# A change to a kernel

A Trainium2 kernel in raw Bass. Each change is traced through the code before it is run; then its result is given, and at the end why.

## The inputs

From the reference program:

~~~python
kernel_name = 'mk_cond_resid_d2_seqx_r4_0dcb30'
~~~

The reference program's inputs, by name, type and shape:

~~~text
x: float32 [2, 1024, 256]
cond_1024: float32 [2, 256]
L0_cond_Wx: float32 [256, 1024]
L0_cond_Wh: float32 [256, 1024]
L0_cond_b: float32 [1024]
L1_cond_weight: float32 [256, 256]
~~~

## The kernel

This version passes the check below.

~~~python
import concourse.bass as bass
from concourse import mybir
from contextlib import ExitStack
P = 128
EPS = 1e-8
F32 = mybir.dt.float32
ACT = mybir.ActivationFunctionType
ALU = mybir.AluOpType
def build(nc, x, cond, Wx, Wh, b, w, out):
    B, SEQ, D = x.shape
    K = D // P
    G = 4
    Q = P // G
    T = 8
    ROWS = T * B
    SETS = 2
    NB = 8
    BODY = NB * T
    R = BODY
    NBODY = SEQ // BODY
    I_, F_, O_, G_ = range(G)
    NU, NF = 3 * B, 2 * B
    NT = NU + NF + B
    SEL = ([(3 * bb + 1, G_, bb) for bb in range(B)] + [(3 * bb + 2, I_, bb) for bb in range(B)]
           + [(NU + 2 * bb + 1, F_, bb) for bb in range(B)] + [(NU + NF + bb, O_, bb) for bb in range(B)])
    C0 = 3
    CELL_COLS = 16
    SCAN1_OUT = slice(C0, C0 + 2 * NU - 1, 2)
    SCAN2_IN = slice(C0 + 1, C0 + 1 + 3 * NF - 2, 3)
    CELL_IN = slice(C0 + 1, C0 + 1 + 6 * B - 5, 6)
    XSTEP = 1
    YSTEPS = list(range(2, 8))
    YDONE = YSTEPS[-1] + 1
    PRODUCTS = 2
    HEAD = 64
    PIECE = 64
    PIECES = P // PIECE
    HC = 2 * K
    ctx = ExitStack()
    with ctx:
        def sb(name, shape):
            return ctx.enter_context(nc.sbuf_tensor(name, shape, F32))
        def sem(name):
            return ctx.enter_context(nc.semaphore(name))
        wx_sb = sb("wx_sb", [P, K, G * D])
        wh_sb = sb("wh_sb", [P, K, G * D])
        bias_sb = sb("bias_sb", [P, G * D])
        ones = sb("ones", [P, Q])
        ident = sb("ident", [P, P])
        sel = sb("sel", [P, T, NT])
        xin = sb("xin", [P, D])
        xT = sb("xT", [P, K, SEQ + R, B])
        xblk = sb("xblk", [P, SETS, K, T, B])
        hst = sb("hst", [P, SETS, K, T * (Q + B)])
        xh = sb("xh", [P, K, B, R])
        gates = sb("gates", [P, K, P])
        scan1_add = sb("scan1_add", [P, NU])
        cell = sb("cell", [P, K, CELL_COLS])
        warmed = sb("warmed", [P, 1])
        tanhc = sb("tanhc", [P, K, B])
        condT = sb("condT", [P, K, B])
        ysq = sb("ysq", [P, K, B])
        yscale = sb("yscale", [P, K, B])
        w_sb = sb("w_sb", [P, K, D])
        wsq = sb("wsq", [P, K, D])
        demod = sb("demod", [P, B, D])
        wmod = sb("wmod", [P, B, K, D])
        ores = sb("ores", [P, NBODY + 1, D])
        pA = [[ctx.enter_context(nc.psum_tensor(f"pA{s}{j}", [P, 512], F32)) for j in range(K)] for s in range(SETS)]
        pT = [ctx.enter_context(nc.psum_tensor(f"pT{j}", [P, 512], F32)) for j in range(K)]
        pX = [ctx.enter_context(nc.psum_tensor(f"pX{s}", [P, 512], F32)) for s in range(2)]
        x_loaded, cond_loaded, w_loaded, wx_loaded, wh_loaded, bias_loaded, out_written = (sem(n) for n in (
            "x_loaded", "cond_loaded", "w_loaded", "wx_loaded", "wh_loaded", "bias_loaded", "out_written"))
        buffers_zeroed, ident_zeroed, ident_ready, operands_ready = (sem(n) for n in (
            "buffers_zeroed", "ident_zeroed", "ident_ready", "operands_ready"))
        ys_ready, squares_ready, demod_summed, demod_added, demod_rooted, demod_ready, wmod_ready = (sem(n) for n in (
            "ys_ready", "squares_ready", "demod_summed", "demod_added", "demod_rooted", "demod_ready", "wmod_ready"))
        x_transposed, xT_ready, xblk_ready, block_filled = (sem(n) for n in (
            "x_transposed", "xT_ready", "xblk_ready", "block_filled"))
        xh_ready, result_summed, result_ready = (sem(n) for n in ("xh_ready", "result_summed", "result_ready"))
        sums_ready = [sem(f"sums_ready{j}") for j in range(K)]
        sigmoids_ready = [sem(f"sigmoids_ready{j}") for j in range(K)]
        gates_transposed = [sem(f"gates_transposed{j}") for j in range(K)]
        u_ready = [sem(f"u_ready{j}") for j in range(K)]
        cell_ready = [sem(f"cell_ready{j}") for j in range(K)]
        cells_kept = sem("cells_kept")
        tanh_ready = [sem(f"tanh_ready{j}") for j in range(K)]
        h_ready = [sem(f"h_ready{j}") for j in range(K)]
        block = ctx.enter_context(nc.Block())
        def chunk(q, j):
            return slice(q * D + j * P, q * D + (j + 1) * P)
        def hcols(ls, j):
            blk, t = divmod(ls, T)
            return hst[:, blk % SETS, j, (Q + B) * t:(Q + B) * t + B]
        @block.sync
        def _(sp):
            def load(body):
                for bb in range(B):
                    sp.dma_start(xin[bb * R:(bb + 1) * R, :], x[bb, bass.ds(body * R, R), :]).then_inc(x_loaded, 16)
            def store(body):
                for bb in range(B):
                    sp.dma_start(out[bb, bass.ds(body * R, R), :],
                                 ores[bb * R:(bb + 1) * R, bass.ds(body + 1, 1), :].rearrange("p o d -> p (o d)")
                                 ).then_inc(out_written, 16)
            load(0)
            sp.dma_start(w_sb[:, :, :], w.rearrange("(k p) o -> p k o", p=P)).then_inc(w_loaded, 16)
            sp.dma_start(wx_sb[:, :, :], Wx.rearrange("(k p) g -> p k g", p=P)).then_inc(wx_loaded, 16)
            for body in (1, 2):
                sp.wait_ge(x_transposed, K * body)
                load(body)
            with sp.Fori(1, NBODY - 2) as it:
                sp.wait_ge(x_transposed, it * K + 2 * K)
                load(it + 2)
                sp.wait_ge(result_ready, it + 1)
                store(it - 1)
            sp.wait_ge(x_transposed, NBODY * K)
            load(NBODY - 1)
            for body in range(NBODY - 3, NBODY):
                sp.wait_ge(result_ready, body + 2)
                store(body)
            sp.wait_ge(out_written, 16 * B * NBODY)
        @block.gpsimd
        def _(pool):
            pool.memset(ident[:, :], 0.0).then_inc(ident_zeroed, 1)
            pool.wait_ge(ident_zeroed, 1)
            pool.affine_select(out=ident[:, :], in_=ident[:, :], compare_op=ALU.not_equal, fill=1.0,
                               base=0, pattern=[[-1, P]], channel_multiplier=1).then_inc(ident_ready, 1)
            for n in range(HC):
                pool.memset(xh[:, n // 2, :, n % 2 * (R // 2):(n % 2 + 1) * (R // 2)], 0.0).then_inc(xh_ready, 1)
            pool.wait_ge(xT_ready, K)
            pool.tensor_copy(xblk[:, 0, :, :, :], xT[:, :, 0:T, :]).then_inc(xblk_ready, 1)
            with pool.Fori(0, NBODY) as it:
                for n in range(NB):
                    st = n % SETS
                    blk = it * NB + n
                    pool.wait_ge(block_filled, blk + 1)
                    pool.wait_ge(xh_ready, blk * HC + HC)
                    if n == NB - 1:
                        pool.wait_ge(xT_ready, it * K + 2 * K)
                    pool.tensor_copy(xblk[:, 1 - st, :, :, :],
                                     xT[:, :, bass.ds((it * NB + (n + 1)) * T, T), :]).then_inc(xblk_ready, 1)
                    for j in range(K):
                        pool.wait_ge(h_ready[j], (it * NB + (n + 1)) * T + 1)
                    if n == 0:
                        pool.wait_ge(result_summed, it + 1)
                    for j in range(K):
                        diag = [hst[:, m, j, :].rearrange("p (t c) -> p t c", c=Q + B)[:, :, 0:B] for m in range(SETS)]
                        xhj = xh[:, j, :, n * T:(n + 1) * T].rearrange("p b t -> p t b")
                        pool.tensor_tensor(xhj[:, 0:T - 1, :], xblk[:, st, j, 0:T - 1, :],
                                           diag[st][:, 1:T, :], ALU.add).then_inc(xh_ready, 1)
                        pool.tensor_tensor(xhj[:, T - 1:T, :], xblk[:, st, j, T - 1:T, :],
                                           diag[1 - st][:, 0:1, :], ALU.add).then_inc(xh_ready, 1)
        @block.scalar
        def _(act):
            for bb in range(B):
                act.dma_start(condT[:, :, bb], cond[bb, :].rearrange("(k p) -> p k", p=P),
                              allow_slow_non_contiguous=True).then_inc(cond_loaded, 16)
            act.wait_ge(buffers_zeroed, 1)
            act.dma_start(bias_sb[0:1, :], b.rearrange("(a n) -> a n", a=1)).then_inc(bias_loaded, 16)
            act.dma_start(wh_sb[:, :, :], Wh.rearrange("(k p) g -> p k g", p=P)).then_inc(wh_loaded, 16)
            act.wait_ge(demod_added, 1)
            act.activation(demod[:, :, :], demod[:, :, :], ACT.Sqrt).then_inc(demod_rooted, 1)
            act.activation(warmed[:, :], ones[:, 0:1], ACT.Sigmoid)
            def result(slot):
                act.wait_ge(result_summed, slot + 1)
                act.activation(ores[:, bass.ds(slot, 1), :].rearrange("p o d -> p (o d)"), pX[0][:, 0:D],
                               ACT.Copy).then_inc(result_ready, 1)
            with act.Fori(0, NBODY) as it:
                i = it * BODY
                for ls in range(BODY):
                    st, t = divmod(ls, T)
                    st %= SETS
                    for j in range(K):
                        act.wait_ge(sums_ready[j], i + (ls + 1))
                        for lo in range(0, P, PIECE):
                            act.activation(gates[:, j, lo:lo + PIECE], pA[st][j][:, lo:lo + PIECE],
                                           ACT.Sigmoid).then_inc(sigmoids_ready[j], 1)
                    for j in range(K):
                        act.wait_ge(cell_ready[j], i + (ls + 1))
                        act.activation(tanhc[:, j, :], pT[j][:, NT + 1:NT + NF:2], ACT.Tanh,
                                       scale=2.0).then_inc(tanh_ready[j], 1)
                    if ls == YDONE:
                        result(it)
            result(NBODY)
        @block.tensor
        def _(pe):
            def transposes(k):
                pe.transpose(pX[1][:, k * P:(k + 1) * P], xin[:, k * P:(k + 1) * P], ident[:, :]).then_inc(x_transposed, 1)
            pe.wait_ge(ident_ready, 1)
            pe.wait_ge(x_loaded, 16 * B)
            for k in range(K):
                transposes(k)
            pe.wait_ge(squares_ready, 1)
            for bb in range(B):
                for k in range(K):
                    last = pe.matmul(pX[0][:, bb * D:(bb + 1) * D], ysq[:, k, bb:bb + 1].broadcast_to([P, P]), wsq[:, k, :],
                                     start=(k == 0), stop=(k == K - 1))
            last.then_inc(demod_summed, 1)
            def filler(bank):
                pe.matmul(pX[bank][0:Q, 3 * P:4 * P], ones[:, :], wh_sb[:, 0, 0:P], start=True, stop=True)
            def fill(st, j, part):
                for q in range(G):
                    if part == 0:
                        last = pe.matmul(pA[st][j][q * Q:(q + 1) * Q, 0:P], ones[:, :], bias_sb[:, chunk(q, j)],
                                         start=True, stop=False, skip_group_check=True)
                    else:
                        last = pe.matmul(pA[st][j][q * Q:q * Q + ROWS, 0:P], xblk[:, st, part - 1, :, :],
                                         wx_sb[:, part - 1, chunk(q, j)], start=False, stop=False, skip_group_check=True)
                return last
            FILLS = [(j, part) for j in range(K) for part in range(1 + K)]
            def rec(st, t, j, k, lo=0, hi=P):
                M = B * (t + 1)
                for q in range(G):
                    last = pe.matmul(pA[st][j][q * Q:q * Q + M, lo:hi], hst[:, st, k, Q * t:Q * t + M],
                                     wh_sb[:, k, q * D + j * P + lo:q * D + j * P + hi],
                                     start=False, stop=True, skip_group_check=True)
                return last
            pe.wait_ge(operands_ready, 4)
            pe.wait_ge(xblk_ready, 1)
            for j, part in FILLS:
                last = fill(0, j, part)
            last.then_inc(block_filled, 1)
            for _ in range(24):
                filler(1)
            LAYER = ([(k, wmod, lo) for k in range(K) for lo in range(0, D, P)] + [(k, ident, k * P) for k in range(K)])
            def layer(n):
                k, what, lo = LAYER[n]
                for bb in range(B):
                    rhs = ident[:, :] if what is ident else wmod[:, bb, k, lo:lo + P]
                    last = pe.matmul(pX[0][bb * R:(bb + 1) * R, lo:lo + P], xh[:, k, bb, :], rhs, start=(n == 0),
                                     stop=(n == len(LAYER) - 1), skip_group_check=True)
                if n == len(LAYER) - 1:
                    last.then_inc(result_summed, 1)
            with pe.Fori(0, NBODY) as it:
                i = it * BODY
                for ls in range(BODY):
                    blk, t = divmod(ls, T)
                    st = blk % SETS
                    pe.wait_ge(h_ready[0], i + (ls + 1))
                    rec(st, t, 0, 0)
                    rec(st, t, 1, 0, 0, HEAD)
                    pe.wait_ge(h_ready[1], i + (ls + 1))
                    rec(st, t, 0, 1).then_inc(sums_ready[0], 1)
                    rec(st, t, 1, 0, HEAD, P)
                    pe.wait_ge(cells_kept, i + (ls + 1))
                    rec(st, t, 1, 1).then_inc(sums_ready[1], 1)
                    for j in range(K):
                        for n in range(PIECES):
                            lo = n * PIECE
                            pe.wait_ge(sigmoids_ready[j], (i + ls) * PIECES + (n + 1))
                            last = pe.matmul(pT[j][lo:lo + PIECE, 0:NT], gates[:, j, lo:lo + PIECE], sel[:, t, :],
                                             start=True, stop=True)
                        last.then_inc(gates_transposed[j], 1)
                    work = 0
                    n = t - (T - len(FILLS))
                    if n >= 0:
                        work = 1
                        if n == 0:
                            pe.wait_ge(xblk_ready, it * NB + (blk + 2))
                        last = fill(1 - st, *FILLS[n])
                        if n == len(FILLS) - 1:
                            last.then_inc(block_filled, 1)
                    if ls == XSTEP:
                        pe.wait_ge(x_loaded, it * (16 * B) + 2 * 16 * B)
                        for k in range(K):
                            transposes(k)
                    if ls in YSTEPS:
                        work += 1
                        if ls == YSTEPS[0]:
                            pe.wait_ge(xh_ready, it * (NB * HC) + HC)
                        layer(YSTEPS.index(ls))
                    for _ in range(PRODUCTS - work):
                        filler(0 if ls < YSTEPS[0] else 1)
            pe.wait_ge(xh_ready, (NBODY * NB + 1) * HC)
            for n in range(len(LAYER)):
                layer(n)
        @block.vector
        def _(dve):
            dve.memset(bias_sb[:, :], 0.0).then_inc(buffers_zeroed, 1)
            dve.memset(ones[:, :], 1.0).then_inc(operands_ready, 1)
            dve.memset(hst[:, :, :, :], 0.0).then_inc(buffers_zeroed, 1)
            dve.memset(sel[:, :, :], 0.0).then_inc(buffers_zeroed, 1)
            dve.memset(cell[:, :, :], 0.0).then_inc(buffers_zeroed, 1)
            dve.memset(scan1_add[:, :], 0.0).then_inc(buffers_zeroed, 1)
            dve.wait_ge(buffers_zeroed, 5)
            dve.memset(scan1_add[:, 0:NU:3], 1.0)
            dve.memset(scan1_add[:, 1:NU:3], -0.5)
            dve.wait_ge(ident_ready, 1)
            for n, q, bb in SEL:
                dve.tensor_copy(sel[:, :, n], ident[:, q * Q + bb:q * Q + ROWS:B])
            def untangle(k, row):
                dve.wait_ge(x_transposed, row // R * K + K)
                dve.tensor_copy(xT[:, k, bass.ds(row, R), :].rearrange("p t b -> p b t"),
                                pX[1][:, k * P:(k + 1) * P].rearrange("p (b t) -> p b t", b=B)).then_inc(xT_ready, 1)
            for k in range(K):
                untangle(k, 0)
            dve.wait_ge(cond_loaded, 16 * B)
            dve.tensor_scalar(yscale[:, :, :], condT[:, :, :], 1.0 / D ** 0.5, None, ALU.mult).then_inc(ys_ready, 1)
            dve.wait_ge(ys_ready, 1)
            dve.tensor_tensor(ysq[:, :, :], yscale[:, :, :], yscale[:, :, :], ALU.mult)
            dve.wait_ge(w_loaded, 16)
            dve.tensor_tensor(wsq[:, :, :], w_sb[:, :, :], w_sb[:, :, :], ALU.mult).then_inc(squares_ready, 1)
            g_cols = slice(G_ * D, (G_ + 1) * D)
            dve.wait_ge(bias_loaded, 16)
            dve.tensor_scalar(bias_sb[:, g_cols], bias_sb[:, g_cols], 2.0, None, ALU.mult).then_inc(operands_ready, 1)
            dve.wait_ge(wx_loaded, 16)
            dve.tensor_scalar(wx_sb[:, :, g_cols], wx_sb[:, :, g_cols], 2.0, None, ALU.mult).then_inc(operands_ready, 1)
            dve.wait_ge(wh_loaded, 16)
            dve.tensor_scalar(wh_sb[:, :, g_cols], wh_sb[:, :, g_cols], 2.0, None, ALU.mult).then_inc(operands_ready, 1)
            dve.wait_ge(demod_summed, 1)
            dve.tensor_scalar(demod[:, :, :], pX[0][:, :].rearrange("p (b d) -> p b d", b=B), EPS, None,
                              ALU.add).then_inc(demod_added, 1)
            dve.wait_ge(demod_rooted, 1)
            dve.reciprocal(demod[:, :, :], demod[:, :, :]).then_inc(demod_ready, 1)
            dve.wait_ge(demod_ready, 1)
            for bb in range(B):
                for k in range(K):
                    dve.scalar_tensor_tensor(out=wmod[:, bb, k, :], in0=w_sb[:, k, :], scalar=yscale[:, k, bb:bb + 1],
                                             in1=demod[:, bb, :], op0=ALU.mult, op1=ALU.mult).then_inc(wmod_ready, 1)
            dve.wait_ge(wmod_ready, B * K)
            dve.memset(tanhc[:, :, :], 0.0).then_inc(cells_kept, 1)
            for j in range(K):
                dve.tensor_copy(hcols(0, j), condT[:, j, :]).then_inc(h_ready[j], 1)
            with dve.Fori(0, NBODY) as it:
                i = it * BODY
                for ls in range(BODY):
                    blk, t = divmod(ls, T)
                    if t == T - 1:
                        dve.wait_ge(xh_ready, it * (NB * HC) + (blk + 1) * HC)
                    for step, j in (("u", 0), ("cell", 0), ("u", 1), ("h", 0), ("cell", 1), ("keep", 0), ("h", 1),
                                    ("keep", 1)):
                        if step == "u":
                            dve.wait_ge(gates_transposed[j], i + (ls + 1))
                            dve.tensor_tensor_scan(cell[:, j, SCAN1_OUT], pT[j][:, 0:NU], scan1_add[:, :], 0.0,
                                                   ALU.mult, ALU.add).then_inc(u_ready[j], 1)
                        elif step == "cell":
                            dve.wait_ge(u_ready[j], i + (ls + 1))
                            dve.tensor_tensor_scan(pT[j][:, NT:NT + NF], pT[j][:, NU:NU + NF],
                                                   cell[:, j, SCAN2_IN], 0.0, ALU.mult, ALU.add).then_inc(cell_ready[j], 1)
                        elif step == "keep":
                            dve.wait_ge(cell_ready[j], i + (ls + 1))
                            keep = dve.tensor_copy(cell[:, j, CELL_IN], pT[j][:, NT + 1:NT + NF:2])
                            if j == K - 1:
                                keep.then_inc(cells_kept, 1)
                        else:
                            dve.wait_ge(tanh_ready[j], i + (ls + 1))
                            dve.tensor_tensor(hcols(ls + 1, j), tanhc[:, j, :], pT[j][:, NU + NF:NT],
                                              ALU.mult).then_inc(h_ready[j], 1)
                    if ls == XSTEP + 1:
                        for k in range(K):
                            untangle(k, (it + 1) * R)
_INS = ['x', 'cond_1024', 'L0_cond_Wx', 'L0_cond_Wh', 'L0_cond_b', 'L1_cond_weight']
_OUTS = [((2, 1024, 256), 'float32')]
def kernel(**inputs):
    import numpy as _np
    import concourse.bacc as _bacc
    from concourse import mybir as _mybir
    from concourse.bass_utils import run_bass_kernel_spmd as _run
    nc = _bacc.Bacc("TRN2", target_bir_lowering=False, num_devices=1)
    arrays, args = {}, []
    for name in _INS:
        a = _np.ascontiguousarray(inputs[name])
        arrays[f"in_{name}_dram"] = a
        args.append(nc.dram_tensor(f"in_{name}_dram", a.shape, _mybir.dt.from_np(a.dtype), kind="ExternalInput").ap())
    for i, (shape, dtype) in enumerate(_OUTS):
        dt = _mybir.dt.from_np(_np.dtype(dtype))
        args.append(nc.dram_tensor(f"out_{i}_dram", shape, dt, kind="ExternalOutput").ap())
    build(nc, *args)
    r = _run(nc, [arrays], core_ids=[0])
    got = tuple(r.results[0][f"out_{i}_dram"] for i in range(len(_OUTS)))
    return got[0]
~~~

## The check

Each version is built for the chip and then run in the instruction-level simulator with its race detector on. The run must end, and the outputs must be finite and agree with the reference within bounds. A version can fail by a data race, a semaphore race, a deadlock, NaN or inf, wrong values, a read of memory that it has not written, or a refusal by the build. The simulator fills memory that was never written with NaN and refuses most reads of bytes that still belong to an earlier tile. The race detector takes semaphore waits and drains, with what follows from them, as order. Queue order serves between TensorE's matmuls and transposes, except in the row-tile case below; on another engine it does not order a compute instruction's write after an earlier compute instruction's read, whatever the distance. It also counts as data races, when nothing orders them, two engines on one PSUM bank and 32-partition quadrant, reads included; two matmuls from different row tiles of one tiling mode into one bank and quadrant; and two Pool instructions in which different Q7 cores both read or both write the same 16 partitions, the cores being counted from each operand's start partition. A wait on an engine's compute instruction covers its earlier compute instructions. Most reads of SBUF or PSUM bytes last written under another tensor's name are refused, padding included.

## Change 1, to the kernel above

~~~diff
--- before.py
+++ after.py
@@ -27,7 +27,7 @@
     CELL_COLS = 16
     SCAN1_OUT = slice(C0, C0 + 2 * NU - 1, 2)
     SCAN2_IN = slice(C0 + 1, C0 + 1 + 3 * NF - 2, 3)
-    CELL_IN = slice(C0 + 1, C0 + 1 + 6 * B - 5, 6)
+    SCAN2_OUT = slice(C0 - 2, C0 - 2 + 3 * NF - 2, 3)
     XSTEP = 1
     YSTEPS = list(range(2, 8))
     YDONE = YSTEPS[-1] + 1
@@ -55,7 +55,7 @@
         xh = sb("xh", [P, K, B, R])
         gates = sb("gates", [P, K, P])
         scan1_add = sb("scan1_add", [P, NU])
-        cell = sb("cell", [P, K, CELL_COLS])
+        cell = sb("cell", [P, 2, K, CELL_COLS])
         warmed = sb("warmed", [P, 1])
         tanhc = sb("tanhc", [P, K, B])
         condT = sb("condT", [P, K, B])
@@ -82,8 +82,6 @@
         sigmoids_ready = [sem(f"sigmoids_ready{j}") for j in range(K)]
         gates_transposed = [sem(f"gates_transposed{j}") for j in range(K)]
         u_ready = [sem(f"u_ready{j}") for j in range(K)]
-        cell_ready = [sem(f"cell_ready{j}") for j in range(K)]
-        cells_kept = sem("cells_kept")
         tanh_ready = [sem(f"tanh_ready{j}") for j in range(K)]
         h_ready = [sem(f"h_ready{j}") for j in range(K)]
         block = ctx.enter_context(nc.Block())
@@ -176,9 +174,12 @@
                             act.activation(gates[:, j, lo:lo + PIECE], pA[st][j][:, lo:lo + PIECE],
                                            ACT.Sigmoid).then_inc(sigmoids_ready[j], 1)
                     for j in range(K):
-                        act.wait_ge(cell_ready[j], i + (ls + 1))
-                        act.activation(tanhc[:, j, :], pT[j][:, NT + 1:NT + NF:2], ACT.Tanh,
-                                       scale=2.0).then_inc(tanh_ready[j], 1)
+                        act.wait_ge(u_ready[j], i + (ls + 1))
+                        for bb in range(B):
+                            c, f, u = C0 + 1 + 6 * bb, NU + 2 * bb + 1, C0 + 4 + 6 * bb
+                            last = act.activation(tanhc[:, j, bb:bb + 1], pT[j][:, f:f + 1], ACT.Tanh,
+                                                  scale=cell[:, ls % 2, j, c:c + 1], bias=cell[:, ls % 2, j, u:u + 1])
+                        last.then_inc(tanh_ready[j], 1)
                     if ls == YDONE:
                         result(it)
             result(NBODY)
@@ -242,7 +243,6 @@
                     pe.wait_ge(h_ready[1], i + (ls + 1))
                     rec(st, t, 0, 1).then_inc(sums_ready[0], 1)
                     rec(st, t, 1, 0, HEAD, P)
-                    pe.wait_ge(cells_kept, i + (ls + 1))
                     rec(st, t, 1, 1).then_inc(sums_ready[1], 1)
                     for j in range(K):
                         for n in range(PIECES):
@@ -280,11 +280,11 @@
             dve.memset(ones[:, :], 1.0).then_inc(operands_ready, 1)
             dve.memset(hst[:, :, :, :], 0.0).then_inc(buffers_zeroed, 1)
             dve.memset(sel[:, :, :], 0.0).then_inc(buffers_zeroed, 1)
-            dve.memset(cell[:, :, :], 0.0).then_inc(buffers_zeroed, 1)
+            dve.memset(cell[:, :, :, :], 0.0).then_inc(buffers_zeroed, 1)
             dve.memset(scan1_add[:, :], 0.0).then_inc(buffers_zeroed, 1)
             dve.wait_ge(buffers_zeroed, 5)
-            dve.memset(scan1_add[:, 0:NU:3], 1.0)
-            dve.memset(scan1_add[:, 1:NU:3], -0.5)
+            dve.memset(scan1_add[:, 0:NU:3], 2.0)
+            dve.memset(scan1_add[:, 1:NU:3], -1.0)
             dve.wait_ge(ident_ready, 1)
             for n, q, bb in SEL:
                 dve.tensor_copy(sel[:, :, n], ident[:, q * Q + bb:q * Q + ROWS:B])
@@ -318,7 +318,6 @@
                     dve.scalar_tensor_tensor(out=wmod[:, bb, k, :], in0=w_sb[:, k, :], scalar=yscale[:, k, bb:bb + 1],
                                              in1=demod[:, bb, :], op0=ALU.mult, op1=ALU.mult).then_inc(wmod_ready, 1)
             dve.wait_ge(wmod_ready, B * K)
-            dve.memset(tanhc[:, :, :], 0.0).then_inc(cells_kept, 1)
             for j in range(K):
                 dve.tensor_copy(hcols(0, j), condT[:, j, :]).then_inc(h_ready[j], 1)
             with dve.Fori(0, NBODY) as it:
@@ -327,21 +326,15 @@
                     blk, t = divmod(ls, T)
                     if t == T - 1:
                         dve.wait_ge(xh_ready, it * (NB * HC) + (blk + 1) * HC)
-                    for step, j in (("u", 0), ("cell", 0), ("u", 1), ("h", 0), ("cell", 1), ("keep", 0), ("h", 1),
-                                    ("keep", 1)):
+                    for step, j in (("u", 0), ("cell", 0), ("u", 1), ("h", 0), ("cell", 1), ("h", 1)):
                         if step == "u":
                             dve.wait_ge(gates_transposed[j], i + (ls + 1))
-                            dve.tensor_tensor_scan(cell[:, j, SCAN1_OUT], pT[j][:, 0:NU], scan1_add[:, :], 0.0,
+                            dve.tensor_tensor_scan(cell[:, ls % 2, j, SCAN1_OUT], pT[j][:, 0:NU], scan1_add[:, :], 0.0,
                                                    ALU.mult, ALU.add).then_inc(u_ready[j], 1)
                         elif step == "cell":
                             dve.wait_ge(u_ready[j], i + (ls + 1))
-                            dve.tensor_tensor_scan(pT[j][:, NT:NT + NF], pT[j][:, NU:NU + NF],
-                                                   cell[:, j, SCAN2_IN], 0.0, ALU.mult, ALU.add).then_inc(cell_ready[j], 1)
-                        elif step == "keep":
-                            dve.wait_ge(cell_ready[j], i + (ls + 1))
-                            keep = dve.tensor_copy(cell[:, j, CELL_IN], pT[j][:, NT + 1:NT + NF:2])
-                            if j == K - 1:
-                                keep.then_inc(cells_kept, 1)
+                            dve.tensor_tensor_scan(cell[:, (ls + 1) % 2, j, SCAN2_OUT], pT[j][:, NU:NU + NF],
+                                                   cell[:, ls % 2, j, SCAN2_IN], 0.0, ALU.mult, ALU.add)
                         else:
                             dve.wait_ge(tanh_ready[j], i + (ls + 1))
                             dve.tensor_tensor(hcols(ls + 1, j), tanhc[:, j, :], pT[j][:, NU + NF:NT],
~~~

### Trace

1. Hunks in order.
- Constants: `CELL_IN` goes, `SCAN2_OUT` comes.
- `cell` becomes `[P, 2, K, CELL_COLS]`, 128 more bytes per partition.
- `cell_ready[j]` and `cells_kept` are removed.
- ACT: tanh waits on `u_ready[j]`, reads one `pT[j]` column per batch row, and takes scale and bias from `cell`.
- PE: `pe.wait_ge(cells_kept, ...)` goes.
- DVE setup: the `cell` memset gets one more index; `scan1_add` becomes 2.0 and -1.0; the `tanhc` memset goes.
- DVE loop: scan 1 writes `cell[:, ls % 2]`, scan 2 writes SBUF `cell[:, (ls + 1) % 2]` instead of `pT[j]`, and both `keep` steps go.

2. Indices, with B=2, K=2, NU=6, NF=4, NT=12, C0=3. `SCAN1_OUT` is slice(3, 14, 2): 3, 5, 7, 9, 11, 13. `SCAN2_IN` is slice(4, 14, 3): 4, 7, 10, 13. `SCAN2_OUT` is slice(1, 11, 3): 1, 4, 7, 10. All are below 16, and the lengths 6, 4, 4 match the operands.

3. Arithmetic. Scan 1 for each bb: column 3bb of `sel` is zero, so the state becomes 2; then 2·sigmoid(2g) − 1 = tanh(g); then i·tanh(g). That last value lands at 7 (bb=0) and 13 (bb=1). Scan 2: element 0 is 0·state + cell[4] = c0; element 1 is f·c0 + cell[7]; element 2 is cell[10] = c1; element 3 is f·c1 + cell[13]. The new cells go to places 4 and 10 of the other half, where step ls+1 reads them. The old code kept half the cell and used `scale=2.0`; the full cell now needs none. The values agree.

4. ACT operands. For bb=0: c=4, f=7, u=7; for bb=1: c=10, f=9, u=13. `pT[j]` columns 7 and 9 are the forget gates placed by `SEL`. tanh(f·c + u) is the tanh of the new cell. Are pointer scale and bias legal? The Trainium skill (ScalarE: Activation LUTs) gives `func(scale * in + bias)` with each an immediate or a per-partition [128,1] operand; these slices are [P, 1] fp32 in SBUF. Scan 2 has one PSUM tensor input, one SBUF input and an SBUF output, which keeps to the limit of one PSUM tensor input.

5. Parity: is the half carried across trips of `Fori`? BODY is 64, so ls=63 writes half 0 and ls=0 of the next trip reads half 0. At the first trip half 0 places 4 and 10 are the zeros of the memset, waited for by `buffers_zeroed, 5`. The five increments remain: `bias_sb`, `hst`, `sel`, `cell`, `scan1_add`.

6. Place 7 is written by scan 2 of step ls (junk) and by scan 1 of step ls+1, both in half (ls+1)%2. Does anything order them? Scan 1 waits for `gates_transposed[j]` at i+ls+2. Those transposes wait for sigmoids, which wait for `sums_ready[0]` or `[1]`; PE issues both after `pe.wait_ge(h_ready[1], ...)`. The `("h", 1)` of step ls is the last DVE instruction of its list, so waiting on it covers cell 0 and cell 1 of that step. The chain comes back to DVE, and the order holds.

7. WAR on `cell` between engines: scan 2 of step ls writes half (ls+1)%2, which ACT read at step ls−1. DVE waited for `tanh_ready[j]` at step ls−1 before its h. That is ordered. Scan 2 of step ls reads places 4 and 10 written by scan 2 of ls−1, covered by the chain of step 6, and places 7 and 13 by `dve.wait_ge(u_ready[j], ...)`.

8. Removed waits. `cells_kept` protected the keep copies of `pT[1]` and the `tanhc` memset. Both are gone. PE rewriting `pT[j]` at ls+1 needs all reads of step ls finished: DVE's reads end by h 1, and ACT's reads precede `tanh_ready[j]`, which h j waits for. `tanhc` is written whole by ACT (bb 0 and 1) before h reads it, and its next overwrite follows through the same chain.

9. Removed `cell_ready`: it also made ACT's tanh wait for scan 2. What now separates ACT's read of `pT[j]` from scan 2's read of `pT[j]`? At ls=0, j=0:
- DVE: scan 1 reads `pT[0][:, 0:NU]` and increments `u_ready[0]` to 1; then `dve.wait_ge(u_ready[j], i + (ls + 1))` passes at 1 and scan 2 reads `pT[j][:, NU:NU + NF]`.
- ACT: `act.wait_ge(u_ready[j], i + (ls + 1))` passes at the same 1 and the activation reads `pT[j][:, f:f + 1]`, column 7, then 9.
Each `pT[j]` is [P, 512] fp32, one whole 2 KiB bank, and both reads span all 128 partitions, so all four quadrants.

10. Could another line order those two? ACT increments `tanh_ready[0]`, but DVE waits for it only at `("h", 0)`, two steps after `("cell", 0)`. In the other direction, scan 2 no longer increments anything, and ACT waits for no later DVE instruction before the tanh of that j. For j=1 the list has `("u", 1), ("h", 0), ("cell", 1)`: the wait for `tanh_ready[0]` orders ACT's reads of `pT[0]`, but not its reads of `pT[1]`, which follow `u_ready[1]`. So both j remain unordered, at every ls. Both instructions only read, and the columns overlap; does that excuse them? The Trainium skill (PSUM) states that two engines on one bank and quadrant at once raise `PSUM_COLLISION`, a ScalarE read with a VectorE read included, and the check counts reads too.

11. Was this order present before? Old ACT waited for `cell_ready[j]`, after scan 2 had finished; the old keep copy of j came after `("h", j)`, which had waited for `tanh_ready[j]`. The old pair was thus closed both ways, and the removal opens it.

12. Other remaining places. `tanh_ready[j]` still rises once per step, as `last` is the final activation and a wait on it covers the earlier one. `u_ready[j]` has a single incrementing instruction per step, so its two waiters meet definite values. No wait lacks its increment, and ACT's new wait for `u_ready[j]` closes no cycle, so there is no deadlock. The remaining users of `cells_kept` and `cell_ready` are all removed.

13. Weighing: values, indices, parity, coverage and operand forms hold. The fault is the unordered pair of ACT tanh and DVE scan 2 on `pT[j]`'s bank, released by the same `u_ready[j]` value in the first time step. It exists on every schedule as a missing order. The forecast is a data race on a PSUM bank.

Verdict before the run: it fails with a data race (chance of passing: 4 in 100).

### Result

The version failed with a data race.

~~~text
PsumBankConflict: PSUM bank conflict (core 0): Activation READ(pT0) and the earlier DVE READ(pT0) both use PSUM bank 4, partitions 0-31, and nothing orders them: the earlier instruction is DVE instruction #34 and engine Activation is only synchronized with DVE instructions through #33.
Prior Instruction I-4176 : DVE TensorScalarPtr wait:S[u_ready0]>=R[DVE_tmp_4171] out=[dt.float32@cell_set+33:[[64, 128], [3, 4]]] in=[dt.float32@pT0_set+6:[[512, 128], [1, 4]], 0, dt.float32@cell_set+4:[[64, 128], [3, 4]]] op0=AluOpType.mult reverse0=False op1=AluOpType.add reverse1=False apply_transpose=False is_tensor_scalar_addr=False is_scalar_tensor_tensor=True is_tensor_tensor_scan=True negate_second_output=False 
Current Instruction I-386 : ACT Activation wait:S[u_ready0]>=R[Activation_tmp_377] out=[dt.float32@tanhc_set:[[4, 128], [1, 1]]] in=[dt.float32@pT0_set+7:[[512, 128], [1, 1]], dt.float32@cell_set+7:[[64, 128], [1, 1]], dt.float32@cell_set+4:[[64, 128], [1, 1]], 0] func=ActivationFunctionType.Tanh 
~~~

## Trying a fix

Steps 9 and 10 found it: ACT I-386 reads `pT0` column 7 and DVE I-4176, scan 2, reads from column 6, both released by `u_ready0`. ACT is synchronized only through DVE #33, while scan 2 is #34. Scan 2 must wait for `tanh_ready[j]`, so tanh still need not wait for it.

~~~diff
--- before.py
+++ after.py
@@ -334,4 +334,5 @@
                         elif step == "cell":
                             dve.wait_ge(u_ready[j], i + (ls + 1))
+                            dve.wait_ge(tanh_ready[j], i + (ls + 1))
                             dve.tensor_tensor_scan(cell[:, (ls + 1) % 2, j, SCAN2_OUT], pT[j][:, NU:NU + NF],
                                                    cell[:, ls % 2, j, SCAN2_IN], 0.0, ALU.mult, ALU.add)
~~~

ACT's reads of `pT[j]` now end before scan 2 for both j, and `("h", 1)` stays last, so `h_ready[1]` still covers scan 2 before PE rewrites the banks. Tanh needs only scan 1, so the wait closes no cycle; `tanh_ready[j]` keeps one increment per step. The halves of `cell` stay ordered through the gate chain. The remaining risk is a fault that the first message hid, such as one in the pointer operands. Chance of passing: 91 in 100.

The patched version passed the check.

The run confirms that the added wait orders ACT's tanh and scan 2; the patched version was not run on a chip. It cures the fault and keeps the tanh ahead of scan 2. Given up are the overlap of those two and, since `("cell", 0)` precedes `("u", 1)`, scan 1 of j=1 before the tanh of j=0. The `u_ready[j]` wait before scan 2 and the `tanh_ready[j]` wait in `("h", j)` now add no order.

## Why change 1 failed

The message reports reads by two engines of one bank and quadrant with no order between them. The Trainium skill's PSUM page states that two engines on one bank and quadrant at once, a ScalarE read with a VectorE read included, raise `PSUM_COLLISION`, and that colliding reads mostly return wrong data. Before the change, `cell_ready[j]` put the tanh after scan 2, and the keep copy followed the `tanh_ready[j]` wait of `("h", j)`. A chip would be harmed whenever the reads overlap (not run).

The trace in hindsight. The forecast was right. Steps 9 and 10 decided it, and they hold. The result confirms, for j=0, that two reads count as a conflict. The j=1 pair of step 10 follows from the same lines but is not named by the message, and was not run alone. The patched version orders both pairs with one line, because the wait for `tanh_ready[j]` now stands before scan 2 of each j.

To carry over. When one engine's wait is moved to an earlier instruction of another engine, list every later access by that other engine to the same PSUM bank and quadrant, reads too, and find the wait, on either side, that separates each from the first engine's access.
